# A change to a kernel

A Trainium2 kernel in raw Bass. Each change is traced through the code before it is run; then its result is given, and at the end why.

## The inputs

The reference program's inputs, by name, type and shape:

~~~text
x: float32 [1, 2048, 256]
ctx_1024: float32 [1, 1601, 256]
L0_attn_Wq: float32 [256, 256]
L0_attn_Wk: float32 [256, 256]
L0_attn_Wv: float32 [256, 256]
L0_attn_Wo: float32 [256, 256]
L0_xattn_Wq: float32 [256, 1024]
L0_xattn_bq: float32 [1024]
L0_xattn_Wk: float32 [256, 1024]
L0_xattn_bk: float32 [1024]
L0_xattn_Wv: float32 [256, 1024]
L0_xattn_bv: float32 [1024]
L0_xattn_Wo: float32 [1024, 256]
L0_xattn_bo: float32 [256]
L0_xattn_ln_gamma: float32 [256]
L0_xattn_ln_beta: float32 [256]
L0_ffn_kernel: bfloat16 [256, 256]
L0_ffn_input_scale: float32 [1]
L0_ffn_kernel_scale: float32 [1]
L0_ffn_bias: bfloat16 [256]
~~~

## The kernel

This version passes the check below. Parts that the changes do not touch are left out, as marked.

~~~python
from collections import namedtuple
from contextlib import ExitStack
import numpy as np
import concourse.bass as bass
from concourse import mybir
F32, F32R = mybir.dt.float32, mybir.dt.float32r
BF16, F16, I32 = mybir.dt.bfloat16, mybir.dt.float16, mybir.dt.int32
ALU, ACT, AX = mybir.AluOpType, mybir.ActivationFunctionType, mybir.AxisListType
P = 128
T, D, S = 2048, 256, 1601
NT = T // P
DC = D // P
H = 16
DH1, DH2 = D // H, 64
NS, NFULL = -(-S // P), S // P
SE = S + S % 2
# ... lines 17 to 30 stand in the diff
MINUS_POS, POS, ONES, ZEROS = 2 * H, 2 * H + 2, 2 * H + 4, 2 * H + 6
STACKED = 4 * DH1
NSTACK = 3
# ... lines 34 to 42 stand in the diff
LAST = S - LAST_AT
CROSS_CHUNKS = [[(0, QUARTER, QUARTER), (QUARTER, 2 * QUARTER, QUARTER)],
                [(2 * QUARTER, 2 * QUARTER + LAST + LAST % 2, LAST), (LAST_AT, LAST_AT + LAST + LAST % 2, LAST)]]
def slopes():
    return np.asarray([2.0 ** (-8.0 * h / H) for h in range(1, H + 1)], np.float32) * np.float32(4)
def alibi_rows():
    pos = np.arange(T, dtype=np.float32)
    whole = slopes()
# ... lines 51 to 63 left out
class Order:
# ... lines 65 to 68 left out
    def put(self, kind, *at, wide=0):
        self.stages.append(Stage(kind, at, self.uses))
        self.uses += wide
# ... lines 72 to 79 left out
    def sweep1(self, cross, h, at_once=False):
# ... lines 81 to 105 left out
    def sweep2(self, cross, h):
        def product():
            b, j, s = self.pending.pop(0)
            self.put("values", cross, h, b, j, s)
            if j == (NS if cross else TB * b + TB) - 1:
                self.put("finish", cross, h, b)
                if cross and h % GH == GH - 1:
                    self.after(3, lambda: self.group_out(h // GH, b))
                elif not cross and h == H - 1:
                    self.put("self_load", b)
                    self.after(3, lambda: self.self_out(b))
        def step(b, j):
            self.put("scores", cross, h, b, j, self.step)
            self.pending.append((b, j, self.step))
            self.step += 1
            if len(self.pending) > LAG:
                product()
            self.pass_step()
        def drain():
            while self.pending:
                product()
        steps = []
        for b in range(NB):
            for j in range(NS if cross else TB * b + TB):
                work = TB if cross else min(TB, TB * b + TB - j) + 1
                steps.append((work, lambda b=b, j=j: step(b, j), b))
        steps.append((1, drain, NB - 1))
        return steps
# ... lines 134 to 146 left out
    def tail(self, b):
        self.put("tail_load", b)
        wide = {"turn": 1, "product": 1}
        for n, kind in enumerate(("statistics", "add_norm", "to_fp8", "rounded", "turn", "product", "store")):
# ... lines 151 to 153 left out
    def project_pair(self, p, queries=True, keys=True):
# ... lines 155 to 157 left out
        if queries:
            steps += [(7, lambda b=b: self.put("project_queries", p, b, wide=1)) for b in range(2)]
            steps.append((0, lambda: self.put("pair_end", p)))
        return steps
    def head_operands(self, h):
# ... lines 163 to 170 stand in the diff
        for work, step, _ in main:
            while at < len(side) and start + (end - start) * side_done / side_whole <= done / whole:
                side_done += side[at][0]
                at += 1
                side[at - 1][1]()
            step()
            done += work
        for _, step in side[at:]:
            step()
# ... lines 180 to 190 left out
    def build(self):
        put = self.put
# ... lines 193 to 207 left out
        first = self.sweep1(False, 0, at_once=True)
# ... lines 209 to 213 left out
        for h in range(H):
# ... lines 215 to 220 left out
            elif h < H - 1:
                context = []
                if h == H - 2:
                    context = [(2, lambda b=b: put("context_turn", b, wide=1)) for b in range(-(-S // BQ))]
                    context += self.project_pair(0, queries=False)
# ... lines 226 to 234 stand in the diff
        for b in range(NB):
            put("resid_turn", b, wide=1)
        put("cross_fill", 1)
        put("resid_bias")
# ... lines 239 to 245 stand in the diff
                put("tail_weights_load")
            if h == H - 1:
                put("tail_weights")
            if h + 1 < H:
# ... lines 250 to 263 left out
class Room:
# ... lines 265 to 267 left out
        self.first = nc.sbuf_base - size
        self.at = 0
    def take(self, shape, dt):
        buf = self.nc.alloc_sbuf_tensor_at(f"{self.name}_{self.count}", [P, *shape], dt,
                                           offset=self.first + self.at)
        self.count += 1
        self.at += -(-int(np.prod(shape)) * mybir.dt.size(dt) // 32) * 32
        assert self.at <= self.size
        return buf[(slice(None),) * (len(shape) + 1)]
    def empty(self):
        self.at = 0
# ... lines 279 to 281 left out
        self.engine, self.past = engine, {}
    def wait_ge(self, sem, count):
        if self.past.get(id(sem), 0) < count:
            self.past[id(sem)] = count
            self.engine.wait_ge(sem, count)
class Steps:
    def __init__(self, sem):
        self.sem, self.count = sem, 0
    def on(self, ins):
        self.count += 1
        ins.then_inc(self.sem, 1)
        return self.count
# ... lines 294 to 296 left out
def _decoder(nc, ctx, A, out):
    def sb(name, shape, dt, stack=ctx):
        return stack.enter_context(nc.sbuf_tensor(name, shape, dt))
    def sem(name):
        return ctx.enter_context(nc.semaphore(name))
    order = Order()
    stages = order.stages
    use_of = {(s.kind, *s.at): s.use for s in stages}
# ... lines 305 to 310 left out
    negate_no, rows_no = {a: n for n, a in enumerate(negates)}, {a: n for n, a in enumerate(rows_at)}
    scores_at = [s.at for s in stages if s.kind == "scores"]
    values_at = [s.at for s in stages if s.kind == "values"]
    finish_no = {s.at: n for n, s in enumerate(s for s in stages if s.kind == "finish")}
# ... lines 315 to 322 stand in the diff
    x_in = [sem(f"x_in{i}") for i in range(2)]
    w_self_in, alibi_in, small_in = sem("w_self_in"), sem("alibi_in"), sem("small_in")
# ... lines 325 to 327 left out
    stack_in = [sem(f"stack_in{i}") for i in range(NSTACK)]
    shift_in = [[sem(f"shift_in{i}_{b}") for b in range(NB)] for i in range(NSTACK)]
    middle_out = [sem(f"middle_out{i}") for i in range(2)]
    stored = [sem(f"stored{i}") for i in range(2)]
# ... lines 332 to 350 stand in the diff
    y_scaled, y_biased, y_added = sem("y_scaled"), sem("y_biased"), sem("y_added")
    inverse_made, w8_scaled, w8_made = sem("inverse_made"), sem("w8_scaled"), sem("w8_made")
    dve_step, pool_step = sem("dve_step"), sem("pool_step")
    def full(use):
        return wide_full[use % 2], use // 2 + 1
    def free(use):
        return wide_free[use % 2], use // 2 + 1
# ... lines 358 to 363 left out
    meanvar = sb("meanvar", [P, NT, 2], F32)
    rstd = sb("rstd", [P, NT], F32)
    minus_half = sb("minus_half", [P, NT], F32)
    maxima = sb("maxima", [P, 2, NT, 2], F32)
# ... lines 368 to 378 stand in the diff
    o_t = sb("o_t", [P, DC, BQ], F32)
    wide = [ctx.enter_context(nc.psum_tensor(f"wide{i}", [P, 2 * BQ], F32)) for i in range(2)]
    scores = [ctx.enter_context(nc.psum_tensor(f"scores{i}", [P, BQ], F32)) for i in range(2)]
    sums = ctx.enter_context(nc.psum_tensor("sums", [P, 2, BQ], F32))
    parts_room = Room(nc, sb, "parts_room", 4 * DC * T * 4)
    stack_rooms = [Room(nc, sb, f"stack_room{i}", 2 * T * 4) for i in range(NSTACK)]
    s1 = ExitStack()
    wo1 = sb("wo1", [P, DC, D], F32, s1)
    part = {(n, p): parts_room.take([DC, T], F32R) for n in "qk" for p in ("hi", "lo")}
    projection_room = stack_rooms[-1]
    x_norm = [projection_room.take([TB, D], F32) for i in range(2)]
# ... lines 390 to 397 stand in the diff
    room = parts_room.empty()
    wq2, wk2 = ([room.take([DC, P], F32) for _ in range(2)] for _ in range(2))
    q_pair, k_pair = room.take([T], F32), room.take([SE], F32)
# ... lines 401 to 416 stand in the diff
    gamma, beta = norm_room.take([D], F32), norm_room.take([D], F32)
    bias8 = norm_room.take([D], BF16)
    w8_raw, w8 = norm_room.take([DC, D], BF16), norm_room.take([DC, D], BF16)
    x_bf, xq, y_bf = ([norm_room.take([HT, D], BF16) for _ in range(2)] for _ in range(3))
# ... lines 421 to 427 left out
    def tiles(b):
        return slice(TB * b, TB * b + TB)
# ... lines 430 to 433 left out
    def stacks_landed(h):
        return stack_in[h % NSTACK], 16 * (3 + 11 * (h // NSTACK + 1))
# ... lines 436 to 448 left out
    def tensor_program(engine):
        pe = Waiting(engine)
        def take(use):
            if use >= 2:
                pe.wait_ge(*free(use - 2))
            return wide[use % 2]
        def transposes(use, src, rows=BQ):
# ... lines 456 to 479 left out
        for kind, at, use in stages:
# ... lines 481 to 503 left out
            elif kind == "chunk":
# ... lines 505 to 518 left out
                for n, (b0, b1, real) in enumerate(todo[ch]):
                    masked = not cross and ch == len(todo) - 1 and n == len(todo[ch]) - 1
                    for j, (q, k) in enumerate(operands):
                        last = engine.matmul(slot[:, n * BQ:n * BQ + b1 - b0], q[:, i * P:(i + 1) * P],
                                             k[:, b0:b1], start=j == 0,
                                             stop=j == len(operands) - 1 and not masked)
                    if masked:
                        last = engine.matmul(slot[:, n * BQ + real - P:n * BQ + real], ident_bf[:, :],
                                             mask_rows[:, :], start=False, stop=True)
                last.then_inc(wide_full[use % 2], 1)
            elif kind == "rows":
                cross, h, b = at
                slot = take(use)
                pe.wait_ge(shift_ready, negate_no[at] + 1)
                engine.transpose(slot[0:TB, 0:P], shift[:, h % 2, tiles(b)],
                                 ident[:, :]).then_inc(wide_full[use % 2], 1)
            elif kind == "scores":
                cross, h, b, j, s = at
# ... lines 537 to 543 stand in the diff
                                  start=True, stop=False)
                    engine.matmul(slot[:kw, :], k_high[h % 2][:, j * P:j * P + kw], q_low[h % 2][:, block(b)],
                                  start=False, stop=True).then_inc(scored, 1)
                else:
                    q0 = max(b * BQ, j * P)
                    n = (b + 1) * BQ - q0
                    last = engine.matmul(slot[:, 0:n], k_stack[h % NSTACK][:, j * P:(j + 1) * P],
                                         q_stack[h % NSTACK][:, q0:q0 + n], start=True, stop=j < TB * b)
                    if j >= TB * b:
                        last = engine.matmul(slot[:, 0:P], ident_bf[:, :], mask_cols[:, :], start=False,
                                             stop=True)
                    last.then_inc(scored, 1)
# ... lines 556 to 588 stand in the diff
                transposes(use, o_self[:, tiles(at[0]), :])
            elif kind == "self_project":
                pe.wait_ge(*free(use_of["self_turn", at[0]]))
# ... lines 592 to 607 left out
            elif kind == "value_tiles":
                pair, t0 = at
                g, c0, wd = pair * HP // GH, (pair * HP % GH) * DH2, HP * DH2
                slot = take(use)
# ... lines 612 to 643 left out
            elif kind == "tail_product":
                b, i = at
                slot = take(use)
                pe.wait_ge(*free(use_of["tail_turn", b, i]))
                pe.wait_ge(w8_made, 1)
                for n in range(HT):
                    for kc in range(DC):
                        last = engine.matmul(slot[:, n * D:(n + 1) * D], xq_t[i][:, kc, n * P:(n + 1) * P],
                                             w8[:, kc, :], start=kc == 0, stop=kc == DC - 1)
                last.then_inc(wide_full[use % 2], 1)
    def scalar_program(engine):
        act = Waiting(engine)
        def turned(use, dst, rows=BQ):
            act.wait_ge(*full(use))
            engine.copy(dst, wide[use % 2][:, :].rearrange("p (c t) -> p c t", c=DC)[:, :, 0:rows]) \
                .then_inc(wide_free[use % 2], 1)
        for kind, at, use in stages:
            if kind == "turn":
                turned(use, norm_t[:, :, block(at[0])])
            elif kind == "queries_keys":
                b, = at
                for n, name in enumerate("qk"):
                    act.wait_ge(*full(use + n))
                    engine.copy(part[name, "hi"][:, :, block(b)],
                                wide[(use + n) % 2][:, :].rearrange("p (c t) -> p c t", c=DC)) \
# ... lines 669 to 681 stand in the diff
                act.wait_ge(*full(use))
                if n >= 2:
                    act.wait_ge(*shift_landed(*rows_at[n - 2]))
                engine.copy(shift_hi[:, b % 2, :], wide[use % 2][0:TB, 0:P]).then_inc(row_hi_made, 1)
            elif kind == "scores":
                cross, h, b, j, s = at
# ... lines 688 to 715 stand in the diff
                turned(use, o_t[:, :, :])
            elif kind == "context_turn":
# ... lines 718 to 720 left out
            elif kind in ("project_keys", "project_queries"):
                p, b = at
                dst, bias, n = (k_pair, bk2, S) if kind == "project_keys" else (q_pair, bq2, T)
                k0, k1 = 2 * b * BQ, min(n, 2 * (b + 1) * BQ)
                act.wait_ge(*full(use))
# ... lines 726 to 730 left out
                engine.activation(dst[:, k0:k1], wide[use % 2][:, 0:k1 - k0], ACT.Identity,
                                  bias=bias[:, p:p + 1]).then_inc(wide_free[use % 2], 1)
            elif kind == "resid_turn":
                turned(use, norm_t[:, :, block(at[0])])
            elif kind == "split_queries":
# ... lines 736 to 738 left out
                act.wait_ge(*free(use_of["project_queries", h // HP, 1]))
                if h >= 2:
                    act.wait_ge(scored, last_step(True, h - 2, NB - 1) + 1)
                engine.copy(q_dup[i][0:DH2, c], q_pair[r:r + DH2, c]).then_inc(q_hi_made, 1)
            elif kind == "split_keys":
                h, = at
                i, r = h % 2, (h % HP) * DH2
                act.wait_ge(cross_filled, i + 1)
                engine.copy(k_high[i][0:DH2, 0:S], k_pair[r:r + DH2, 0:S]).then_inc(k_hi_made, 1)
# ... lines 748 to 764 stand in the diff
                    act.wait_ge(*full(use_of["cross_project", g, b - 1]))
                elif g:
                    act.wait_ge(*full(use_of["cross_project", g - 1, NB - 1]))
                else:
                    act.wait_ge(*full(use_of["self_project", NB - 1]))
                turned(use, o_t[:, :, :])
            elif kind == "tail_weights":
                act.wait_ge(inverse_made, 1)
                act.wait_ge(q_lo_made, 2 * H)
                act.wait_ge(q_hi_made, 2 * H)
                engine.activation(quant_y[0], w8_raw.rearrange("p c n -> p (c n)"), ACT.Copy,
                                  scale=inv_scales[:, 1:2]).then_inc(w8_scaled, 1)
            elif kind == "tail_to_fp8":
# ... lines 778 to 782 left out
                engine.activation(quant_y[i], x_bf[i].rearrange("p t d -> p (t d)"), ACT.Copy,
                                  scale=inv_scales[:, 0:1]).then_inc(x_scaled, 1)
# ... lines 785 to 801 left out
    def vector_program(engine):
        dve = Waiting(engine)
        chain = Steps(dve_step)
        def after_last():
            dve.wait_ge(dve_step, chain.count)
# ... lines 807 to 836 left out
        for kind, at, use in stages:
            if kind == "norm":
# ... lines 839 to 841 left out
                if b >= X_NORM:
                    dve.wait_ge(*full(use_of["turn", b - X_NORM]))
                normalise(stats_of["norm", b], x_norm[b % X_NORM], x_blocks[b % 2], b)
            elif kind == "queries_keys":
                b, = at
                for n, name in enumerate("qk"):
                    dve.wait_ge(parts_hi, 2 * b + n + 1)
                    engine.tensor_tensor(part[name, "lo"][:, :, block(b)],
# ... lines 850 to 867 stand in the diff
                real = {real for _, _, real in segments}
                if len(real) == 1:
                    src = slot[:, :].rearrange("p (n k) -> p n k", k=BQ)[:, 0:len(segments), 0:real.pop()]
                    axes = AX.XY
                else:
                    src, axes = slot[:, 0:BQ + segments[1][2]], AX.X
                dve.wait_ge(consts_set, ALL_CONSTS)
                dve.wait_ge(*full(use))
                engine.tensor_reduce(maxima[:, h % 2, i, ch:ch + 1], src, axes, ALU.max) \
                    .then_inc(wide_free[use % 2], 1)
                newest_max = free(use)
            elif kind == "negate":
                cross, h, b = at
                dve.wait_ge(*newest_max)
# ... lines 882 to 894 stand in the diff
                dve.wait_ge(row_hi_made, n + 1)
                if n >= 2:
                    dve.wait_ge(*shift_landed(*rows_at[n - 2]))
# ... lines 898 to 928 stand in the diff
                dve.wait_ge(*full(use))
                dve.wait_ge(x_in[b % 2], 16 * (2 + b // 2 + 1))
                engine.tensor_tensor(rows[:, :, :], wide[use % 2][:, :].rearrange("p (t d) -> p t d", t=TB),
                                     rows[:, :, :], ALU.add).then_inc(wide_free[use % 2], 1)
            elif kind == "self_norm":
                b, = at
                dve.wait_ge(*free(use_of["self_project", b]))
                statistics(TB * b, TB, lambda t: x_blocks[b % 2][:, t, :])
                dve.wait_ge(scored, last_step(False, H - 3, NB - 1) + 1)
# ... lines 938 to 951 left out
            elif kind == "split_keys":
                h, = at
                i, r = h % 2, (h % HP) * DH2
                dve.wait_ge(*free(use_of["project_keys", h // HP, 1]))
                dve.wait_ge(cross_filled, i + 1)
# ... lines 957 to 961 left out
            elif kind == "value_tiles":
                pair, t0 = at
                g, c0, wd = pair * HP // GH, (pair * HP % GH) * DH2, HP * DH2
# ... lines 965 to 1008 stand in the diff
                dve.wait_ge(*full(use))
                dve.wait_ge(resid_biased, b + 1)
                if g:
                    dve.wait_ge(*free(use_of["cross_project", g - 1, b]))
                engine.tensor_tensor(rb, wide[use % 2][:, :].rearrange("p (t d) -> p t d", t=TB), rb, ALU.add) \
                    .then_inc(wide_free[use % 2], 1)
# ... lines 1015 to 1081 left out
    def pool_program(engine):
        pool = Waiting(engine)
        chain = Steps(pool_step)
        def after_last():
            pool.wait_ge(pool_step, chain.count)
# ... lines 1087 to 1095 left out
        engine.affine_select(out=mask_rows[:, :], in_=mask_rows[:, :], compare_op=ALU.is_ge, fill=MASKED, base=0,
                             pattern=[[-1, P]], channel_multiplier=1).then_inc(consts_set, 1)
        engine.affine_select(out=mask_cols[:, :], in_=mask_cols[:, :], compare_op=ALU.is_ge, fill=MASKED, base=0,
                             pattern=[[1, P]], channel_multiplier=-1).then_inc(consts_set, 1)
        pool.wait_ge(consts_set, ALL_CONSTS)
        for kind, at, use in stages:
            if kind in stats_kinds:
# ... lines 1103 to 1110 left out
                first, n = (TB * at[0], TB) if kind in ("norm", "self_norm") else (TB * at[0] + HT * at[1], HT)
# ... lines 1112 to 1116 left out
            elif kind == "fill":
                i, = at
                if i == NSTACK - 1:
                    for n in range(NB):
                        pool.wait_ge(*full(use_of["self_values", n]))
                engine.drain()
                chain.on(engine.memset(q_stack[i][STACKED:P, :].bitcast(F32), 0.0))
                after_last()
# ... lines 1125 to 1166 stand in the diff
                    pool.wait_ge(values_done, last_step(False, H - 1, NB - 1) + 1)
# ... lines 1168 to 1174 stand in the diff
                chain.on(engine.memset(k_both[i][:, S:SE].bitcast(F32), 0.0))
                after_last()
                chain.on(engine.memset(k_high[i][0:DH2, S:SE].bitcast(F32), 0.0))
# ... lines 1178 to 1180 left out
                engine.memset(k_high[i][DH2:DH2 + 2, :].bitcast(F32), 1.0).then_inc(cross_filled, 1)
                pool.wait_ge(cross_filled, i + 1)
            elif kind == "resid_bias":
                pool.wait_ge(bo2_in, 16)
                for b in range(NB):
                    rb = resid[:, tiles(b), :]
                    pool.wait_ge(*full(use_of["resid_turn", b]))
                    engine.tensor_tensor(rb, rb, bo2[:, :].unsqueeze(1).broadcast_to([P, TB, D]), ALU.add) \
                        .then_inc(resid_biased, 1)
            elif kind == "clear_rows":
                h, = at
                i = h % 2
                if h >= 2:
                    pool.wait_ge(scored, last_step(True, h - 2, NB - 1) + 1)
# ... lines 1195 to 1205 stand in the diff
                engine.tensor_tensor(y_bf[i], y_bf[i], bias8.unsqueeze(1).broadcast_to([P, HT, D]), ALU.add) \
                    .then_inc(y_biased, 1)
            elif kind == "tail_store" and at[0] < NB - 1:
# ... lines 1209 to 1211 left out
                engine.tensor_tensor(xr, xr, y_bf[i], ALU.add).then_inc(y_added, 1)
    def sync_program(engine):
        sp = Waiting(engine)
# ... lines 1215 to 1223 left out
        for kind, at, use in stages:
# ... lines 1225 to 1294 left out
            elif kind == "cross_start":
                sp.wait_ge(values_done, last_step(False, H - 1, NB - 1) + 1)
                sp.wait_ge(*full(use_of["self_project", NB - 1]))
                engine.dma_start(bo2[:, :], A["bo2"].partition_broadcast(P)).then_inc(bo2_in, 16)
            elif kind == "pair_end":
                p, = at
                if p + 2 < NP:
                    sp.wait_ge(*full(use_of["project_queries", p, 1]))
                    sp.wait_ge(*full(use_of["project_keys", p, 1]))
                    load_pair(p + 2)
            elif kind == "cross_project":
                g, b = at
# ... lines 1307 to 1313 stand in the diff
                    sp.wait_ge(*full(use_of["project_queries", p, 1]))
                for dst, name in ((gamma, "gamma"), (beta, "beta"), (bias8, "bias8"), (scales[:, 0:1], "s_in"),
                                  (scales[:, 1:2], "s_w")):
                    engine.dma_start(dst, A[name].partition_broadcast(P)).then_inc(tails_in, 16)
                engine.dma_start(w8_raw, by_chunk(A["w8"])).then_inc(tails_in, 16)
            elif kind == "tail_load":
                b, = at
                for i in range(2):
                    sp.wait_ge(middle_out[i], 32)
# ... lines 1323 to 1350 left out
def kernel(x, ctx_1024, L0_attn_Wq, L0_attn_Wk, L0_attn_Wv, L0_attn_Wo, L0_xattn_Wq, L0_xattn_bq,
# ... lines 1352 to 1369 left out
    ins = {n[:-5]: nc.dram_tensor(n, a.shape, mybir.dt.from_np(a.dtype), kind="ExternalInput").ap()
# ... lines 1371 to 1374 left out
~~~

## The check

Each version is built for the chip and then run in the instruction-level simulator with its race detector on. The run must end, and the outputs must be finite and agree with the reference within bounds. A version can fail by a data race, a semaphore race, a deadlock, NaN or inf, wrong values, a read of memory that it has not written, or a refusal by the build. The simulator fills memory that was never written with NaN and refuses most reads of bytes that still belong to an earlier tile.

## Change 1, to the kernel above

~~~diff
--- before.py
+++ after.py
@@ -17,14 +17,11 @@
 BQ = 512
 NB, TB = T // BQ, BQ // P
 LN_EPS = 1e-5
-POOL_EVERY = 2
 OPERANDS_LAG = 8
 ROWS_LAG = 3
 TAIL_AT, TAIL_APART = (1, 4, 7, 10, 13, 15, 17), 3
 LAG = 4
 MASKED = -1.0e30
-V_BITS = 13
-WEIGHT_BITS = 12
 FP8_MAX = 448.0
 FP8_MIN_NORMAL = 2.0 ** -6
 ROUND_TO_3_BITS = 1.5 * 2.0 ** 20
@@ -34,9 +31,8 @@
 HP = 2
 GH = D // DH2
 NG, NP = H // GH, H // HP
+LAST_VALUES = (NS - 1) // (2 * TB) * 2 * TB
 HT = TB // 2
-VW1, ONE1 = 3 * DH1 + 2, 2 * DH1
-VW2, ONE2 = 2 * DH2 + 2, DH2
 SELF_SCALE, CROSS_SCALE = 1.0 / DH1 ** 0.5, 1.0 / DH2 ** 0.5
 QUARTER = (SE // 4) // 2 * 2
 LAST_AT = (S - (S - 2 * QUARTER - (S - 2 * QUARTER) // 2)) // 2 * 2
@@ -163,8 +159,7 @@
         return [(0, lambda: self.put("clear_rows", h)), (2, lambda: self.put("split_queries", h, 0)),
                 (2, lambda: self.put("split_queries", h, 1)), (2, lambda: self.put("split_keys", h))]
     def head_values(self, pair):
-        return [(6, lambda t0=t0: self.put("value_tiles", pair, t0, wide=1)) for t0 in range(0, NS, 2 * TB)] \
-            + [(4, lambda: self.put("split_values", pair))]
+        return [(6, lambda t0=t0: self.put("value_tiles", pair, t0, wide=1)) for t0 in range(0, NS, 2 * TB)]
     def interleave(self, main, side, start=0.04, end=1.0):
         whole, side_whole = sum(m[0] for m in main), sum(w for w, _ in side) or 1
         at, done, side_done = 0, 0, 0
@@ -226,9 +221,7 @@
                 self.interleave(self.sweep2(False, h), self.mingled(self.sweep1(False, h + 1), context),
                                 start=0.0, end=0.92)
             else:
-                put("clear_pair")
-                *value_tiles, values_split = self.head_values(0)
-                self.interleave(self.sweep2(False, h), value_tiles)
+                self.interleave(self.sweep2(False, h), self.head_values(0))
         while self.soon:
             self.pass_step()
         put("cross_start")
@@ -239,7 +232,6 @@
         first = self.sweep1(True, 0, at_once=True)
         for _, s in self.project_pair(0, keys=False) + self.head_operands(0) + first[0]:
             s()
-        first[1].insert(0, values_split)
         for h in range(H):
             side = []
             if h == H - HP:
@@ -315,8 +307,6 @@
     step_of = {a[:4]: a[4] for a in scores_at}
     def keys_in(at):
         return min(P, S - at[3] * P) if at[0] else P
-    on_pool = [a[4] % POOL_EVERY == 0 and keys_in(a) == P for a in scores_at]
-    lo_before = np.cumsum([0] + on_pool).tolist()
     def last_step(cross, h, b):
         return step_of[cross, h, b, (NS if cross else TB * b + TB) - 1]
     consts_set = sem("consts_set")
@@ -332,19 +322,15 @@
     wide_full = [sem(f"wide_full{i}") for i in range(2)]
     wide_free = [sem(f"wide_free{i}") for i in range(2)]
     scored, values_done = sem("scored"), sem("values_done")
-    exp_hi, exp_full = sem("exp_hi"), sem("exp_full")
-    lo_dve, lo_pool = sem("lo_dve"), sem("lo_pool")
+    exp_done = sem("exp_done")
     shift_ready, row_hi_made = sem("shift_ready"), sem("row_hi_made")
-    sums_copied, recip_ready, block_done = sem("sums_copied"), sem("recip_ready"), sem("block_done")
+    block_done = sem("block_done")
     stats_ready, rstd_ready, normed = sem("stats_ready"), sem("rstd_ready"), sem("normed")
     parts_hi, parts_lo = sem("parts_hi"), sem("parts_lo")
-    v_first, v_second, v_split = sem("v_first"), sem("v_second"), sem("v_split")
     zero_filled = sem("zero_filled")
     added_self = sem("added_self")
     rows_cleared, q_hi_made, q_lo_made = sem("rows_cleared"), sem("q_hi_made"), sem("q_lo_made")
     k_hi_made, k_lo_made, k_own_made = sem("k_hi_made"), sem("k_lo_made"), sem("k_own_made")
-    pair_cleared, v_added, v_top_made, v_top_all = sem("pair_cleared"), sem("v_added"), sem("v_top_made"), sem("v_top_all")
-    v_scale_made, v_hi_made, v_lo_made = sem("v_scale_made"), sem("v_hi_made"), sem("v_lo_made")
     cross_filled, resid_biased, resid_added = sem("cross_filled"), sem("resid_biased"), sem("resid_added")
     beta_added, x_bf_made, x_scaled = sem("beta_added"), sem("x_bf_made"), sem("x_scaled")
     x_rounded, row_scale_made = sem("x_rounded"), sem("row_scale_made")
@@ -368,11 +354,8 @@
     shift = sb("shift", [P, 2, NT], F32)
     shift_hi = sb("shift_hi", [TB, 2, P], F32R)
     shift_lo = sb("shift_lo", [TB, 2, P], F32R)
-    w_full = [sb(f"w_full{i}", [P, BQ], F32) for i in range(4)]
-    w_hi = [sb(f"w_hi{i}", [P, BQ], F16) for i in range(LAG + 2)]
-    w_lo = [sb(f"w_lo{i}", [P, BQ], F16) for i in range(LAG + 2)]
-    NW, NF = len(w_hi), len(w_full)
-    o_sb = [sb(f"o_sb{i}", [P, TB, 2 * DH2 + 1], F32) for i in range(2)]
+    weights = [sb(f"weights{i}", [P, BQ], F32) for i in range(LAG + 4)]
+    NW = len(weights)
     recip = sb("recip", [P, 2, TB], F32)
     norm_room = Room(nc, sb, "norm_room", DC * T * 4)
     norm_t = norm_room.take([DC, T], F32)
@@ -390,8 +373,7 @@
     wq1, wk1, wv1 = (projection_room.take([DC, D], F32) for _ in range(3))
     projection_room.empty()
     q_stack, k_stack = zip(*[(room.take([T], F32R), room.take([T], F32R)) for room in stack_rooms])
-    v_self = sb("v_self", [P, NT, H, VW1], BF16, s1)
-    v_rest = o_t[:, :, :].rearrange("p c t -> p (c t)").rearrange("p (t d) -> p t d", t=TB)
+    v_self = sb("v_self", [P, NT, H, DH1 + 1], F32, s1)
     alibi = sb("alibi", [2 * H + 8, T], F32, s1)
     o_self = norm_t[:, :, :].rearrange("p c t -> p (c t)").rearrange("p (t d) -> p t d", t=NT)
     s1.close()
@@ -401,16 +383,13 @@
     wv2, wo2 = ([room.take([DC, D], F32) for _ in range(2)] for _ in range(2))
     bv2 = [room.take([D], F32) for _ in range(2)]
     bq2, bk2 = room.take([NP], F32), room.take([NP], F32)
-    v_pair = room.take([NS, HP * DH2], F32)
-    v_top, v_power = room.take([2], F32), room.take([2], F32)
-    v_scale, v_unscale = room.take([2], F32), room.take([2], F32)
     ctx_t = room.take([DC, SE], F32)
     o_cross = room.take([NT, D], F32)
     resid_room, *operand_rooms = [stack_rooms[h % NSTACK].empty() for h in range(H - NSTACK, H)]
     resid = resid_room.take([NT, D], F32)
     q_dup, q_low = zip(*[(r.take([T], F32R), r.take([T], F32R)) for r in operand_rooms])
-    k_both, k_high, v_cross = zip(*[(sb(f"k_both{i}", [P, SE], F32R), sb(f"k_high{i}", [P, SE], F32R),
-                                     sb(f"v_cross{i}", [P, NS, HP, VW2], F16)) for i in range(2)])
+    k_both, k_high = zip(*[(sb(f"k_both{i}", [P, SE], F32R), sb(f"k_high{i}", [P, SE], F32R)) for i in range(2)])
+    v_cross = [room.take([NS, HP, DH2 + 1], F32), sb("v_cross1", [P, NS, HP, DH2 + 1], F32)]
     bo2 = sb("bo2", [P, D], F32)
     middle = nc.dram_tensor("x_middle", (T, D), F32, kind="Internal").ap()
     norm_room.empty()
@@ -537,7 +516,7 @@
                 slot = scores[s % 2]
                 pe.wait_ge(*shift_landed(cross, h, b))
                 if s >= 2:
-                    pe.wait_ge(exp_full, s - 1)
+                    pe.wait_ge(exp_done, s - 1)
                 if cross:
                     kw = keys_in(at)
                     engine.matmul(slot[:kw, :], k_both[h % 2][:, j * P:j * P + kw], q_dup[h % 2][:, block(b)],
@@ -556,33 +535,24 @@
             elif kind == "values":
                 cross, h, b, j, s = at
                 kw, i = keys_in(at), s % NW
-                per_bank = 2 if cross else TB
+                n = finish_no[cross, h, b]
                 if cross:
-                    value = v_cross[h // HP % 2][:, j, h % HP, :]
-                    wide_n, narrow_n, last_j = 2 * DH2 + 1, DH2 + 1, NS - 1
-                    pe.wait_ge(v_lo_made, 2 * (h // HP + 1))
+                    value, width, last_j = v_cross[h // HP % 2][:, j, h % HP, :], DH2 + 1, NS - 1
+                    pe.wait_ge(*free(use_of["value_tiles", h // HP, LAST_VALUES]))
                     todo = [(t, t * P) for t in range(TB)]
                 else:
-                    value = v_self[:, j, h, :]
-                    wide_n, narrow_n, last_j = 3 * DH1 + 1, 2 * DH1 + 1, TB * b + TB - 1
-                    pe.wait_ge(v_split, NB)
+                    value, width, last_j = v_self[:, j, h, :], DH1 + 1, TB * b + TB - 1
+                    pe.wait_ge(*free(use_of["self_values", NB - 1]))
                     pe.wait_ge(consts_set, ALL_CONSTS + 1)
                     q0 = max(b * BQ, j * P)
                     todo = [(t, (TB * b + t) * P - q0) for t in range(TB) if TB * b + t >= j]
-                pe.wait_ge(exp_hi, s + 1)
-                if j == 0:
-                    pe.wait_ge(sums_copied, finish_no[cross, h, b])
+                pe.wait_ge(exp_done, s + 1)
+                if j == 0 and n >= 2:
+                    pe.wait_ge(block_done, n - 1)
                 for t, col in todo:
-                    o = sums[:, t // per_bank, (t % per_bank) * (BQ // per_bank):]
-                    engine.matmul(o[:, 0:wide_n], w_hi[i][:kw, col:col + P], value[:kw, 0:wide_n],
-                                  start=j == 0 and t % per_bank == 0, stop=False, skip_group_check=True)
-                    if (t, col) == todo[0]:
-                        if on_pool[s]:
-                            pe.wait_ge(lo_pool, lo_before[s + 1])
-                        else:
-                            pe.wait_ge(lo_dve, s + 1 - lo_before[s + 1])
-                    last = engine.matmul(o[:, 0:narrow_n], w_lo[i][:kw, col:col + P], value[:kw, 0:narrow_n],
-                                         start=False, stop=j == last_j, skip_group_check=True)
+                    last = engine.matmul(sums[:, n % 2, t * P:t * P + width], weights[i][:kw, col:col + P],
+                                         value[:kw, :], start=j == 0 and t == 0, stop=j == last_j,
+                                         skip_group_check=True)
                 last.then_inc(values_done, 1)
             elif kind == "self_turn":
                 pe.wait_ge(block_done, finish_no[False, H - 1, at[0]] + 1)
@@ -669,13 +639,10 @@
                         .then_inc(parts_hi, 1)
             elif kind == "self_values":
                 b, = at
-                vt = v_self[:, tiles(b), :, :]
                 act.wait_ge(*full(use))
-                engine.copy(vt[:, :, :, 0:DH1],
-                            wide[use % 2][:, :].rearrange("p (t h d) -> p t h d", t=TB, h=H)).then_inc(v_first, 1)
-                act.wait_ge(*free(use))
-                engine.copy(vt[:, :, :, DH1:2 * DH1],
-                            v_rest[:, :, :].rearrange("p t (h d) -> p t h d", h=H)).then_inc(v_second, 1)
+                engine.copy(v_self[:, tiles(b), :, 0:DH1],
+                            wide[use % 2][:, :].rearrange("p (t h d) -> p t h d", t=TB, h=H)) \
+                    .then_inc(wide_free[use % 2], 1)
             elif kind == "rows":
                 cross, h, b = at
                 n = rows_no[at]
@@ -688,28 +655,11 @@
                 kw = keys_in(at)
                 n = BQ if cross else (b + 1) * BQ - max(b * BQ, j * P)
                 scale = CROSS_SCALE if cross else SELF_SCALE
-                slot, i, f = scores[s % 2], s % NW, s % NF
                 act.wait_ge(scored, s + 1)
                 if s >= NW:
                     act.wait_ge(values_done, s - NW + 1)
-                engine.activation(w_hi[i][:kw, 0:n], slot[:kw, 0:n], ACT.Exp, scale=scale).then_inc(exp_hi, 1)
-                if s >= NF:
-                    if on_pool[s - NF]:
-                        act.wait_ge(lo_pool, lo_before[s - NF + 1])
-                    else:
-                        act.wait_ge(lo_dve, s - NF + 1 - lo_before[s - NF + 1])
-                engine.activation(w_full[f][:kw, 0:n], slot[:kw, 0:n], ACT.Exp, scale=scale) \
-                    .then_inc(exp_full, 1)
-            elif kind == "finish":
-                cross, h, b = at
-                n = finish_no[at]
-                width = 2 * DH2 + 1 if cross else 3 * DH1 + 1
-                src = sums[:, :, :].rearrange("p b (k n) -> p (b k) n", k=2)[:, 0:TB, 0:width] if cross \
-                    else sums[:, 0, :].rearrange("p (k n) -> p k n", k=TB)[:, :, 0:width]
-                act.wait_ge(values_done, last_step(cross, h, b) + 1)
-                if n >= 2:
-                    act.wait_ge(block_done, n - 1)
-                engine.copy(o_sb[n % 2][:, :, 0:width], src).then_inc(sums_copied, 1)
+                engine.activation(weights[s % NW][:kw, 0:n], scores[s % 2][:kw, 0:n], ACT.Exp, scale=scale) \
+                    .then_inc(exp_done, 1)
             elif kind == "self_turn":
                 if at[0]:
                     act.wait_ge(*full(use_of["self_project", at[0] - 1]))
@@ -748,17 +698,6 @@
                 if r:
                     act.wait_ge(k_lo_made, h + 1)
                     engine.copy(k_both[i][0:DH2, 0:S], k_pair[r:r + DH2, 0:S]).then_inc(k_hi_made, 1)
-            elif kind == "split_values":
-                pair, = at
-                i = pair % 2
-                whole = v_pair[:, :, :].rearrange("p t (h d) -> p t h d", h=HP)
-                act.wait_ge(v_scale_made, pair + 1)
-                act.wait_ge(cross_filled, i + 1)
-                if pair >= 2:
-                    act.wait_ge(values_done, last_step(True, HP * pair - 3, NB - 1) + 1)
-                for ta, tb in ((0, NS // 2), (NS // 2, NS)):
-                    engine.activation(v_cross[i][:, ta:tb, :, 0:DH2], whole[:, ta:tb], ACT.Copy,
-                                      scale=v_scale[:, i:i + 1]).then_inc(v_hi_made, 1)
             elif kind == "cross_turn":
                 g, b = at
                 if b:
@@ -850,18 +789,6 @@
                                          wide[(use + n) % 2][:, :].rearrange("p (c t) -> p c t", c=DC),
                                          part[name, "hi"][:, :, block(b)].bitcast(F32), ALU.subtract) \
                         .then_inc(wide_free[(use + n) % 2], 1)
-            elif kind == "self_values":
-                b, = at
-                vt = v_self[:, tiles(b), :, :]
-                rest4 = v_rest[:, :, :].rearrange("p t (h d) -> p t h d", h=H)
-                dve.wait_ge(v_first, b + 1)
-                if b:
-                    dve.wait_ge(v_split, b)
-                engine.tensor_tensor(rest4, wide[use % 2][:, :].rearrange("p (t h d) -> p t h d", t=TB, h=H),
-                                     vt[:, :, :, 0:DH1], ALU.subtract).then_inc(wide_free[use % 2], 1)
-                dve.wait_ge(v_second, b + 1)
-                engine.tensor_tensor(vt[:, :, :, ONE1 + 1:ONE1 + 1 + DH1], rest4, vt[:, :, :, DH1:2 * DH1],
-                                     ALU.subtract).then_inc(v_split, 1)
             elif kind == "chunk":
                 cross, h, i, ch = at
                 segments, slot = chunks_of(cross, i)[ch], wide[use % 2]
@@ -882,13 +809,8 @@
                 earlier = h - 2 if not cross or h >= 2 else H + h - 2
                 if cross or h >= 2:
                     dve.wait_ge(*full(use_of["rows", cross and h >= 2, earlier, b]))
-                chain.on(engine.tensor_reduce(shift[:, h % 2, tiles(b)], maxima[:, h % 2, tiles(b), :], AX.X,
-                                              ALU.max, negate=True))
-                after_last()
-                scale = CROSS_SCALE if cross else SELF_SCALE
-                engine.tensor_scalar(shift[:, h % 2, tiles(b)], shift[:, h % 2, tiles(b)],
-                                     float(WEIGHT_BITS * np.log(2.0) / scale), None, ALU.add) \
-                    .then_inc(shift_ready, 1)
+                engine.tensor_reduce(shift[:, h % 2, tiles(b)], maxima[:, h % 2, tiles(b), :], AX.X, ALU.max,
+                                     negate=True).then_inc(shift_ready, 1)
             elif kind == "rows":
                 cross, h, b = at
                 n = rows_no[at]
@@ -898,31 +820,25 @@
                 engine.tensor_tensor(shift_lo[:, b % 2, :], wide[use % 2][0:TB, 0:P],
                                      shift_hi[:, b % 2, :].bitcast(F32), ALU.subtract) \
                     .then_inc(wide_free[use % 2], 1)
-            elif kind == "scores":
-                cross, h, b, j, s = at
-                if not on_pool[s]:
-                    kw = keys_in(at)
-                    n = BQ if cross else (b + 1) * BQ - max(b * BQ, j * P)
-                    dve.wait_ge(exp_full, s + 1)
-                    if s >= NW:
-                        dve.wait_ge(values_done, s - NW + 1)
-                    engine.tensor_tensor(w_lo[s % NW][:kw, 0:n], w_full[s % NF][:kw, 0:n],
-                                         w_hi[s % NW][:kw, 0:n], ALU.subtract).then_inc(lo_dve, 1)
             elif kind == "finish":
                 cross, h, b = at
                 n = finish_no[at]
-                one = DH2 if cross else ONE1
-                dve.wait_ge(sums_copied, n + 1)
-                if n >= 2:
-                    dve.wait_ge(block_done, n - 1)
-                last = engine.reciprocal(recip[:, b % 2, :], o_sb[n % 2][:, :, one])
+                dh = DH2 if cross else DH1
+                src = sums[:, n % 2, :].rearrange("p (t d) -> p t d", t=TB)
+                dve.wait_ge(values_done, last_step(cross, h, b) + 1)
+                chain.on(engine.reciprocal(recip[:, b % 2, :], src[:, :, dh]))
+                after_last()
                 if cross:
-                    chain.on(last)
-                    after_last()
-                    i = h // HP % 2
-                    last = engine.tensor_scalar(recip[:, b % 2, :], recip[:, b % 2, :], v_unscale[:, i:i + 1],
-                                                None, ALU.mult)
-                last.then_inc(recip_ready, 1)
+                    g, c0 = h // GH, (h % GH) * DH2
+                    dst = o_cross[:, tiles(b), c0:c0 + DH2]
+                    dve.wait_ge(*full(use_of["context_turn", NB - 1]))
+                    if g:
+                        dve.wait_ge(*full(use_of["cross_turn", g - 1, b]))
+                else:
+                    dst = o_self[:, tiles(b), h * DH1:(h + 1) * DH1]
+                    dve.wait_ge(*full(use_of["self_values", NB - 1]))
+                engine.tensor_tensor(dst, src[:, :, 0:dh], recip[:, b % 2, :].unsqueeze(2).broadcast_to([P, TB, dh]),
+                                     ALU.mult).then_inc(block_done, 1)
             elif kind == "self_project":
                 b, = at
                 rows = x_blocks[b % 2]
@@ -965,44 +881,19 @@
                 end = min(t0 + 2 * TB, NS)
                 dve.wait_ge(*full(use))
                 dve.wait_ge(w_cross_in[g % 2], 48 * (g // 2 + 1))
-                dve.wait_ge(pair_cleared, 1)
-                if pair:
-                    dve.wait_ge(v_lo_made, 2 * pair)
-                    dve.wait_ge(v_hi_made, 2 * pair)
+                if pair >= 2:
+                    dve.wait_ge(values_done, last_step(True, HP * pair - 3, NB - 1) + 1)
+                elif pair == 0:
+                    for h in range(H - NSTACK, H):
+                        dve.wait_ge(*stacks_landed(h))
                 for kw, ta, tb in ((P, t0, min(end, NFULL)), (S - NFULL * P, NFULL, end)):
                     if ta < tb:
-                        bias = bv2[g % 2][:kw, c0:c0 + wd].unsqueeze(1).broadcast_to([kw, tb - ta, wd])
+                        bias = bv2[g % 2][:kw, c0:c0 + wd].rearrange("p (h d) -> p h d", h=HP) \
+                            .unsqueeze(1).broadcast_to([kw, tb - ta, HP, DH2])
                         src = wide[use % 2][:kw, (ta - t0) * wd:(tb - t0) * wd] \
-                            .rearrange("p (t d) -> p t d", d=wd)
-                        last = engine.tensor_tensor(v_pair[:kw, ta:tb, :], src, bias, ALU.add)
+                            .rearrange("p (t h d) -> p t h d", h=HP, d=DH2)
+                        last = engine.tensor_tensor(v_cross[pair % 2][:kw, ta:tb, :, 0:DH2], src, bias, ALU.add)
                 last.then_inc(wide_free[use % 2], 1)
-            elif kind == "split_values":
-                pair, = at
-                i = pair % 2
-                dve.wait_ge(*free(use_of["value_tiles", pair, (NS - 1) // (2 * TB) * 2 * TB]))
-                engine.tensor_reduce(v_top[:, 0:1], v_pair[:, :, :], AX.XY, ALU.max,
-                                     apply_absolute_value=True).then_inc(v_top_made, 1)
-                pw, sc, un = (v[:, i:i + 1] for v in (v_power, v_scale, v_unscale))
-                dve.wait_ge(v_top_all, pair + 1)
-                if pair >= 2:
-                    dve.wait_ge(values_done, last_step(True, HP * pair - 3, NB - 1) + 1)
-                    dve.wait_ge(recip_ready, finish_no[True, HP * pair - 3, NB - 1] + 1)
-                    dve.wait_ge(v_hi_made, 2 * pair)
-                chain.on(engine.tensor_scalar(pw, v_top[:, 1:2], 2.0 ** -100, None, ALU.max))
-                after_last()
-                chain.on(engine.tensor_scalar(pw.bitcast(I32), pw.bitcast(I32), 0x7F800000, None,
-                                              ALU.bitwise_and))
-                after_last()
-                chain.on(engine.tensor_scalar(un, pw, 2.0 ** -V_BITS, None, ALU.mult))
-                after_last()
-                engine.reciprocal(sc, un).then_inc(v_scale_made, 1)
-                dve.wait_ge(v_scale_made, pair + 1)
-                whole = v_pair[:, :, :].rearrange("p t (h d) -> p t h d", h=HP)
-                for n, (ta, tb) in enumerate(((0, NS // 2), (NS // 2, NS))):
-                    dve.wait_ge(v_hi_made, 2 * pair + n + 1)
-                    engine.scalar_tensor_tensor(v_cross[i][:, ta:tb, :, ONE2 + 1:ONE2 + 1 + DH2],
-                                                whole[:, ta:tb], sc, v_cross[i][:, ta:tb, :, 0:DH2],
-                                                ALU.mult, ALU.subtract).then_inc(v_lo_made, 1)
             elif kind == "cross_project":
                 g, b = at
                 rb = resid[:, tiles(b), :]
@@ -1125,42 +1016,7 @@
                 engine.memset(k_stack[i][STACKED:P, :].bitcast(F32), 0.0).then_inc(zero_filled, 1)
                 pool.wait_ge(zero_filled, i + 1)
             elif kind == "self_ones":
-                engine.memset(v_self[:, :, :, ONE1:ONE1 + 1], 1.0).then_inc(consts_set, 1)
-            elif kind == "scores":
-                cross, h, b, j, s = at
-                if on_pool[s]:
-                    n = BQ if cross else (b + 1) * BQ - max(b * BQ, j * P)
-                    pool.wait_ge(exp_full, s + 1)
-                    if s >= NW:
-                        pool.wait_ge(values_done, s - NW + 1)
-                    engine.tensor_tensor(w_lo[s % NW][:, 0:n], w_full[s % NF][:, 0:n], w_hi[s % NW][:, 0:n],
-                                         ALU.subtract).then_inc(lo_pool, 1)
-            elif kind == "finish":
-                cross, h, b = at
-                n = finish_no[at]
-                dh, parts = (DH2, (DH2 + 1,)) if cross else (DH1, (DH1, 2 * DH1 + 1))
-                buf = o_sb[n % 2]
-                pool.wait_ge(sums_copied, n + 1)
-                for at_ in parts:
-                    chain.on(engine.tensor_tensor(buf[:, :, 0:dh], buf[:, :, 0:dh], buf[:, :, at_:at_ + dh], ALU.add))
-                    after_last()
-                pool.wait_ge(recip_ready, n + 1)
-                if cross:
-                    g, c0 = h // GH, (h % GH) * DH2
-                    dst = o_cross[:, tiles(b), c0:c0 + DH2]
-                    pool.wait_ge(*full(use_of["context_turn", NB - 1]))
-                    if g:
-                        pool.wait_ge(*full(use_of["cross_turn", g - 1, b]))
-                else:
-                    dst = o_self[:, tiles(b), h * DH1:(h + 1) * DH1]
-                    pool.wait_ge(*full(use_of["self_values", NB - 1]))
-                engine.tensor_tensor(dst, buf[:, :, 0:dh],
-                                     recip[:, b % 2, :].unsqueeze(2).broadcast_to([P, TB, dh]), ALU.mult) \
-                    .then_inc(block_done, 1)
-            elif kind == "clear_pair":
-                for h in range(H - NSTACK, H):
-                    pool.wait_ge(*stacks_landed(h))
-                engine.memset(v_pair[:, NS - 1, :], 0.0).then_inc(pair_cleared, 1)
+                engine.memset(v_self[:, :, :, DH1:DH1 + 1], 1.0).then_inc(consts_set, 1)
             elif kind in ("cross_start", "cross_fill"):
                 i = 0 if kind == "cross_start" else 1
                 if kind == "cross_start":
@@ -1168,7 +1024,7 @@
                     pool.wait_ge(*full(use_of["self_project", NB - 1]))
                     pool.wait_ge(scored, last_step(False, H - 1, NB - 1) + 1)
                 engine.drain()
-                chain.on(engine.memset(v_cross[i][:, :, :, ONE2:ONE2 + 1], 1.0))
+                chain.on(engine.memset(v_cross[i][:, :, :, DH2:DH2 + 1], 1.0))
                 after_last()
                 chain.on(engine.memset(q_low[i][DH2:P, :].bitcast(F32), 0.0))
                 after_last()
@@ -1195,11 +1051,6 @@
                 engine.drain()
                 engine.memset(q_low[i][DH2:DH2 + 2, :].bitcast(F32), 0.0).then_inc(rows_cleared, 1)
                 pool.wait_ge(rows_cleared, h + 1)
-            elif kind == "split_values":
-                pair, = at
-                pool.wait_ge(v_top_made, pair + 1)
-                engine.partition_all_reduce(v_top[:, 1:2], v_top[:, 0:1], P, bass.bass_isa.ReduceOp.max) \
-                    .then_inc(v_top_all, 1)
             elif kind == "tail_product" and at[0] < NB - 1:
                 b, i = at
                 pool.wait_ge(*free(use))
@@ -1307,7 +1158,7 @@
                 if b == NB - 1 and g + 2 < NG:
                     sp.wait_ge(*full(use))
                     for p in range(g * GH // HP, (g + 1) * GH // HP):
-                        sp.wait_ge(*free(use_of["value_tiles", p, (NS - 1) // (2 * TB) * 2 * TB]))
+                        sp.wait_ge(*free(use_of["value_tiles", p, LAST_VALUES]))
                     load_group(g + 2)
             elif kind == "tail_weights_load":
                 for p in range(NP):
~~~

### Trace

1. The diff, in order.
- Constants: `POOL_EVERY`, `V_BITS`, `WEIGHT_BITS`, `VW1/ONE1`, `VW2/ONE2` go; `LAST_VALUES` comes.
- Order: `split_values` and `clear_pair` stages go.
- Semaphores: `exp_hi/exp_full/lo_*` become `exp_done`; the `v_*`, `sums_copied`, `recip_ready`, `pair_cleared` ones go.
- SBUF: `weights` F32 in `LAG + 4` slots replaces `w_full/w_hi/w_lo/o_sb`; `v_self` F32 with 17 columns; `v_cross[0]` moves into `parts_room`, `v_cross[1]` is its own tensor; `v_pair` and the small scale tiles go.
- PE: one F32 matmul per tile into `sums[:, n % 2, ...]`.
- ACT: one Exp; a single `self_values` copy; `finish` and `split_values` go.
- DVE: plain negated max; `finish` reads PSUM; `value_tiles` writes `v_cross`.
- Pool: loses its scores, finish, clear_pair and all-reduce work; the ones columns are now at `DH1` and `DH2`.
- Sync: uses `LAST_VALUES`.

2. `LAST_VALUES`: NS = 13, TB = 4, so (12 // 8) * 8 = 8. `head_values` puts t0 = 0 and 8, so `use_of["value_tiles", p, 8]` exists. NS and TB are defined above it.

3. Space in `parts_room`, size 4*2*2048*4 = 65536. Takes: wq2/wk2 4096; q_pair 8192; k_pair 6408 rounded to 6432; wv2/wo2 8192; bv2 2048; bq2/bk2 64; ctx_t 12816 rounded to 12832; o_cross 16384. The sum is 58240. `v_cross[0]` is 13*2*65*4 = 6760, rounded to 6784: total 65024, inside. The comprehension variables do not rebind `room`, so it still names `parts_room`. Elsewhere, `weights` takes 16384 against the former 8192 + 12288 + 4128, `v_self` shrinks from 25600 to 17408, and `v_cross` outside the room shrinks from 13520 to 6760. Space is sufficient.

4. Weights ring, NW = 8. ACT at s = 8 does `act.wait_ge(values_done, 1)`, so the values of step 0 have read slot 0. PE values at s waits `exp_done, s + 1`. PE scores s waits `exp_done, s - 1`, the Exp of s-2, which frees `scores[s % 2]`. Values trail by LAG = 4, below 8, so no cycle forms. For s = 20: slot 4, values_done 13, which is step 12. Correct.

5. PSUM accumulation. Block n uses bank n % 2, tile t at column 128t, width 65 or 17. `start=j == 0 and t == 0` clears the bank's bits once; tiles 1 to 3 at j = 0 find clear bits and overwrite, and later j adds. This is the disjoint-columns idiom of the Trainium skill's "PSUM — Partial Sum Buffer" page. In self attention, j = 0 has all four t in `todo`, so every tile gets its first write there. For b = 0, j = 3, q0 = 384: `todo` is t = 3, col 0, inside the 128 columns exponentiated. Sound.

6. Does PE overwrite a bank that DVE still reads? Block n waits `block_done, n - 1`; the increment numbered n-1 is that of finish n-2, the last user of the bank. For n = 2: block_done 1, finish 0. DVE reads bank n % 2 only after `values_done, last_step + 1`, while PE fills the other one. The same page's bank collision needs one bank, so this one closes.

7. DVE `finish`: the reciprocal reads `src[:, :, dh]`, the ones column, with `chain.on` and `after_last` before `recip` is read back. The multiply has one PSUM input and one SBUF input, so it is legal. The waits on `context_turn` and `cross_turn` moved with it from Pool. `block_done` now has DVE as its only incrementer, in order. `o_self` lies in `norm_t`; the wait on `full(self_values, NB-1)` ends PE's reads of it.

8. `self_values`: the ACT copy now gives the one `wide_free` increment that DVE gave before. PE waits `free(self_values, 3)`. The earlier blocks' copies are on the same strict-FIFO ACT queue. The ones column comes from Pool, and PE waits `ALL_CONSTS + 1`. Bytes 0:16 and 16:17 of each 17-element row are disjoint.

9. Who orders the ones column of `v_cross` before PE reads it? Formerly ACT waited `cross_filled, i + 1` before its value copy; that wait went. `cross_start` sets the column in slot 0 in a chain whose last memset increments `cross_filled`. `split_keys` of head 0 waits `cross_filled` 1 and head 1 waits 2. Slot 0 serves heads 0 and 1, slot 1 starts at head 2, and PE's scores consume those key operands first. The ordering survives through the keys; PE's exact operand waits are in left-out lines.

10. First writes into reused memory. `v_cross[0]` at 58240..65000 lies in the former k `lo` part (49152..65536). DVE at pair 0 waits `stacks_landed` for heads 13, 14, 15, the final counts of all three slots, so the loads out of the parts have ended. Pool's ones memset there follows `scored` of the last self step, behind those loads. `v_cross[1]` may lie over `v_self` and `alibi`. Is pair 1 written too early without `cross_filled`? DVE has passed `full(self_project, NB-1)` in its own stream, after the PE self values, and the stack loads were awaited at pair 0. Not early.

11. `ctx_t` moved down from 35808 to 29024, into the q `lo` part, and `o_cross` from 48640 to 41856. The guard of `context_turn` is left out. `k_pair`, written in the same phase, already spans 12288..18720 in the q parts, and a stack's count covers q and k loads together. Nothing printed shows a gap. DVE's writes of `o_cross` come after its stack waits; its other writers are in left-out lines.

12. Reuse of `v_cross[p % 2]`: for pair 2, `HP * pair - 3` = 1, head 1, last user of slot 0; pair 3 gives head 3; pair 7 gives head 11. Could DVE stall PE here? The wait stood in `split_values` and now stands at t0 = 0. It is safe if `head_values(p)` is placed within heads 2p-2 or 2p-1; those lines are left out. PE waits for the last tile's `free`; the first tile precedes it on the DVE FIFO.

13. Operand shapes: bias becomes [kw, n, 2, 64] with steps 0, 64, 1; the destination steps are 130, 65, 1; three free dims each. The last tile has kw = 1601 - 1536 = 65 on both write and read, so clearing the unused rows is not needed now.

14. Numerics: `negate` drops the 2^12 offset, which served fp16. The weights are now about at most 1 in F32, the sum includes the maximum's term, and the offset cancelled in the quotient anyway. F32 against F32 operands replace hi/lo pairs, so accuracy does not fall. No printed line still reads a removed name.

15. Weighing: no fault stands. The riskiest new access is DVE's direct write into `v_cross` inside the old parts, closed by `dve.wait_ge(*stacks_landed(h))` and the `values_done` wait. The remaining doubt is the unseen placement of `head_values` and the guard on the moved `ctx_t`. The forecast is a pass.

Verdict before the run: it passes the check (chance of passing: 84 in 100).

### Result

The version passed the check. It also gave the right result on a Trainium2 chip.

## Why change 1 passed

A near version read memory that it had not written, or went out of bounds:

~~~text
RuntimeError: Attempt to read data for sbuf tensor v_self (id: 52) accessed memory that's potentially conflicting with
  - v_cross0 (line 291, 
~~~

From that version to this one:

~~~diff
--- before.py
+++ after.py
@@ -389,6 +389,6 @@
     resid = resid_room.take([NT, D], F32)
     q_dup, q_low = zip(*[(r.take([T], F32R), r.take([T], F32R)) for r in operand_rooms])
-    k_both, k_high, v_cross = zip(*[(sb(f"k_both{i}", [P, SE], F32R), sb(f"k_high{i}", [P, SE], F32R),
-                                     sb(f"v_cross{i}", [P, NS, HP, DH2 + 1], F32)) for i in range(2)])
+    k_both, k_high = zip(*[(sb(f"k_both{i}", [P, SE], F32R), sb(f"k_high{i}", [P, SE], F32R)) for i in range(2)])
+    v_cross = [room.take([NS, HP, DH2 + 1], F32), sb("v_cross1", [P, NS, HP, DH2 + 1], F32)]
     bo2 = sb("bo2", [P, D], F32)
     middle = nc.dram_tensor("x_middle", (T, D), F32, kind="Internal").ap()
@@ -884,4 +884,7 @@
                 if pair >= 2:
                     dve.wait_ge(values_done, last_step(True, HP * pair - 3, NB - 1) + 1)
+                elif pair == 0:
+                    for h in range(H - NSTACK, H):
+                        dve.wait_ge(*stacks_landed(h))
                 for kw, ta, tb in ((P, t0, min(end, NFULL)), (S - NFULL * P, NFULL, end)):
                     if ta < tb:
~~~

The easiest break is the home of pair 0's values. `self.interleave(self.sweep2(False, h), self.head_values(0))` makes them during the last self head, while PE still reads `v_self`. The older kernel wrote them to `v_pair` in `parts_room`. It filled `v_cross` only later, because `first[1].insert(0, values_split)` put the split into the cross phase.

Now `value_tiles` writes `v_cross[pair % 2]` directly. In the near version both slots were `sb(...)` tensors, allocated after `s1.close()` had given back `v_self`'s space. By the printed allocation order, `k_both0` and `k_high0` take 12816 bytes, and `v_self` lies at about 2048..19456 from `wo1`'s start, so `v_cross0`, at about 12816..19576, overlaps its upper part. The message names that pair: a read of `v_self` meets bytes that are potentially conflicting with `v_cross0`.

The first edit removes that overlap, and the second waits for the stack loads out of the new place. `room.take([NS, HP, DH2 + 1], F32)` puts slot 0 at 58240..65024 of `parts_room`, away from `v_self`. `dve.wait_ge(*stacks_landed(h))` for heads 13 to 15 keeps the write behind the stack loads from the old parts; before, `pair_cleared` carried those waits. Slot 1 may stay outside, since DVE first passes `full(self_project, NB-1)`. The rule, that a reused byte needs its old readers finished, comes from the message and the code.

The trace in hindsight. The forecast was right. Step 10 decided it: it placed `v_cross[0]` in the old k `lo` part, closed that with `stacks_landed`, and closed `v_cross[1]`, which it said may lie over `v_self` and `alibi`, with `self_project`. By the printed allocation order `v_cross1` now begins at about 25632 from `wo1`'s start, so it overlaps `alibi` but not `v_self`. It did not say that pair 0 is written while `v_self` is still live, which is why slot 0 had to move. The total of 65024 in step 3 recounts correctly.

One wording is false: step 8 calls 0:16 and 16:17 bytes, but they are F32 elements; that the two ranges are disjoint still holds. Step 11 is incomplete: `ctx_t` "into the q `lo` part" covers 29024..41856, so it also runs into k `hi` from 32768. Steps 9, 11 and 12 rested on left-out lines: PE's operand waits, the guard of `context_turn` and the placement of `head_values`. The pass found no fault there in the simulator, and the chip run gave the right result.

To carry over. When an intermediate buffer is dropped and its producer writes the final buffer directly, check whether that write now comes earlier than the last read of whatever formerly held the final buffer's bytes, and whether the waits deleted with the intermediate were carried over.
